# A change to a kernel

A Trainium2 kernel in Tile. Each change is traced through the code before it is run; then its result is given, and at the end why.

## The reference

~~~python
import numpy as np
import jax
import jax.numpy as jnp
def _softmax(x, axis=-1):
    return jax.nn.softmax(x, axis=axis)
def _gelu(x):
    return jax.nn.gelu(x, approximate=True)
def _silu(x):
    return jax.nn.silu(x)
def _sigmoid(x):
    return jax.nn.sigmoid(x)
def _layernorm(x, axis=-1, eps=1e-5):
    m = jnp.mean(x, axis=axis, keepdims=True)
    v = jnp.var(x, axis=axis, keepdims=True)
    return (x - m) / jnp.sqrt(v + eps)
def _scatter_add(tgt, idx, src, axis=0):
    return tgt.at[idx].add(src)
def _segment_sum(src, seg, n):
    return jax.ops.segment_sum(src, seg, n)
kernel_name = 'mk_adj_preln_d2_adj_256_894209'
def setup_inputs(seed: int = 0):
    np.random.seed(seed)
    _w = jnp.asarray
    def _rec_inputs():
        import jax
        import jax.numpy as jnp
        _gk = jax.random.key(seed)
        x = -0.0002928 + 1 * jax.random.normal(jax.random.fold_in(_gk, 1), (16, 1024, 256), jnp.float32)
        _a = jax.random.bernoulli(jax.random.fold_in(_gk, 2), 0.03125, (16, 1024, 1024))
        _a = jnp.logical_or(_a, jnp.eye(1024, dtype=bool))
        adj = _a.astype(jnp.int32)
        return x, adj
    x, adj = _rec_inputs()
    def _L0_gnn_setup():
        import jax, jax.numpy as jnp
        import numpy as np
        B, N, DIN, DOUT, H = (8, 2048, 256, 256, 8)
        HD = DOUT // H
        SCALE = HD ** (-0.5)
        key = jax.random.key(seed)
        ks = jax.random.split(key, 10)
        x = jax.random.normal(ks[0], (B, N, DIN), dtype=jnp.float32)
        adj = jax.random.randint(ks[1], (B, N, N), 0, 2, dtype=jnp.int32)
        eye = jnp.eye(N, dtype=jnp.int32)
        adj = jnp.maximum(adj, eye[None])
        s_in = (2.0 / DIN) ** 0.5
        s_out = (2.0 / DOUT) ** 0.5
        Wq = jax.random.normal(ks[2], (DOUT, DIN), dtype=jnp.float32) * s_in
        Wk = jax.random.normal(ks[3], (DOUT, DIN), dtype=jnp.float32) * s_in
        Wv = jax.random.normal(ks[4], (DOUT, DIN), dtype=jnp.float32) * s_in
        Wo = jax.random.normal(ks[5], (DOUT, DOUT), dtype=jnp.float32) * s_out
        bq = jnp.zeros((DOUT,), jnp.float32)
        bk = jnp.zeros((DOUT,), jnp.float32)
        bv = jnp.zeros((DOUT,), jnp.float32)
        bo = jnp.zeros((DOUT,), jnp.float32)
        return {'x': x, 'adj': adj, 'Wq': Wq, 'bq': bq, 'Wk': Wk, 'bk': bk, 'Wv': Wv, 'bv': bv, 'Wo': Wo, 'bo': bo}
    _L0_gnn_all = _L0_gnn_setup()
    _L0_gnn_in = {k: v for k, v in _L0_gnn_all.items() if k in ('Wq', 'bq', 'Wk', 'bk', 'Wv', 'bv', 'Wo', 'bo', )}
    del _L0_gnn_all
    def _L1_gnn_setup():
        import jax, jax.numpy as jnp
        import numpy as np
        LEAKY_SLOPE = 0.2
        NEG_INF = -9000000000000000.0
        def _edge_scores(h, a_k):
            e = jnp.einsum('bid,bjd->bij', h * a_k[:, 0], h)
            return jax.nn.leaky_relu(e, negative_slope=LEAKY_SLOPE)
        key = jax.random.key(seed)
        k1, k2, k3, k4, k5, k6 = jax.random.split(key, 6)
        B, N, D = (32, 512, 256)
        hidden = jax.random.normal(k1, (B, N, D), dtype=jnp.float32)
        adj = jax.random.randint(k2, (B, N, N), 0, 5, dtype=jnp.int32)
        a_0 = jax.random.normal(k3, (D, 1), dtype=jnp.float32)
        a_1 = jax.random.normal(k4, (D, 1), dtype=jnp.float32)
        a_2 = jax.random.normal(k5, (D, 1), dtype=jnp.float32)
        a_3 = jax.random.normal(k6, (D, 1), dtype=jnp.float32)
        return {'hidden': hidden, 'adj': adj, 'a_0': a_0, 'a_1': a_1, 'a_2': a_2, 'a_3': a_3}
    _L1_gnn_all = _L1_gnn_setup()
    _L1_gnn_in = {k: v for k, v in _L1_gnn_all.items() if k in ('a_0', 'a_1', 'a_2', 'a_3', )}
    del _L1_gnn_all
    return {
        "x": x,
        "adj": adj,
        "L0_gnn_Wq": _L0_gnn_in["Wq"],
        "L0_gnn_bq": _L0_gnn_in["bq"],
        "L0_gnn_Wk": _L0_gnn_in["Wk"],
        "L0_gnn_bk": _L0_gnn_in["bk"],
        "L0_gnn_Wv": _L0_gnn_in["Wv"],
        "L0_gnn_bv": _L0_gnn_in["bv"],
        "L0_gnn_Wo": _L0_gnn_in["Wo"],
        "L0_gnn_bo": _L0_gnn_in["bo"],
        "L1_gnn_a_0": _L1_gnn_in["a_0"],
        "L1_gnn_a_1": _L1_gnn_in["a_1"],
        "L1_gnn_a_2": _L1_gnn_in["a_2"],
        "L1_gnn_a_3": _L1_gnn_in["a_3"],
    }
def reference(x, adj, L0_gnn_Wq, L0_gnn_bq, L0_gnn_Wk, L0_gnn_bk, L0_gnn_Wv, L0_gnn_bv, L0_gnn_Wo, L0_gnn_bo, L1_gnn_a_0, L1_gnn_a_1, L1_gnn_a_2, L1_gnn_a_3):
    import jax
    import jax.numpy as jnp
    def _L0_gnn_ref(x, adj, Wq, bq, Wk, bk, Wv, bv, Wo, bo):
        import jax, jax.numpy as jnp
        import numpy as np
        B, N, DIN, DOUT, H = (8, 2048, 256, 256, 8)
        HD = DOUT // H
        SCALE = HD ** (-0.5)
        b, n, _ = x.shape
        def proj(W, bias):
            y = jnp.einsum('bnf,of->bno', x, W) + bias
            return y.reshape(b, n, H, HD).transpose(0, 2, 1, 3)
        Q, K, V = (proj(Wq, bq), proj(Wk, bk), proj(Wv, bv))
        scores = jnp.einsum('bhnd,bhmd->bhnm', Q, K) * SCALE
        mask = adj[:, None, :, :] == 0
        scores = jnp.where(mask, -jnp.inf, scores)
        attn = jax.nn.softmax(scores, axis=-1)
        attn = jnp.nan_to_num(attn, nan=0.0)
        out = jnp.einsum('bhnm,bhmd->bhnd', attn, V)
        out = out.transpose(0, 2, 1, 3).reshape(b, n, DOUT)
        return jnp.einsum('bno,po->bnp', out, Wo) + bo
    def _L1_gnn_ref(hidden, adj, a_0, a_1, a_2, a_3):
        import jax, jax.numpy as jnp
        import numpy as np
        LEAKY_SLOPE = 0.2
        NEG_INF = -9000000000000000.0
        def _edge_scores(h, a_k):
            e = jnp.einsum('bid,bjd->bij', h * a_k[:, 0], h)
            return jax.nn.leaky_relu(e, negative_slope=LEAKY_SLOPE)
        h = hidden
        e_0 = _edge_scores(h, a_0)
        e_1 = _edge_scores(h, a_1)
        e_2 = _edge_scores(h, a_2)
        e_3 = _edge_scores(h, a_3)
        scores = jnp.where(adj == 1, e_0, NEG_INF)
        scores = jnp.where(adj == 2, e_1, scores)
        scores = jnp.where(adj == 3, e_2, scores)
        scores = jnp.where(adj == 4, e_3, scores)
        alpha = jax.nn.softmax(scores, axis=-1)
        return jnp.einsum('bij,bjd->bid', alpha, h)
    h = jnp.maximum(_layernorm(x, axis=-1), 0.0)
    x = x + _L0_gnn_ref(h, adj, L0_gnn_Wq, L0_gnn_bq, L0_gnn_Wk, L0_gnn_bk, L0_gnn_Wv, L0_gnn_bv, L0_gnn_Wo, L0_gnn_bo)
    h = jnp.maximum(_layernorm(x, axis=-1), 0.0)
    x = x + _L1_gnn_ref(h, adj, L1_gnn_a_0, L1_gnn_a_1, L1_gnn_a_2, L1_gnn_a_3)
    return x
_drawn_inputs = setup_inputs
def setup_inputs(seed=0):
    import zlib
    import numpy as np
    out = dict(_drawn_inputs(seed))
    spreads = {'L0_gnn_bq': (0.0, 0.362),
     'L0_gnn_bk': (0.0, 0.8),
     'L0_gnn_bv': (0.0, 0.1),
     'L0_gnn_bo': (0.0, 0.1)}
    factors = {}
    for name, (base, spread) in spreads.items():
        noise = np.random.default_rng([zlib.crc32(name.encode()), seed]).standard_normal(out[name].shape)
        drawn = base * np.exp(spread * noise) if base else spread * noise
        out[name] = jnp.asarray(drawn.astype(out[name].dtype))
    for name, factor in factors.items():
        out[name] = (out[name] * factor).astype(out[name].dtype)
    return out
~~~

## The kernel

This version passes the check below. Parts that the changes do not touch are left out, as marked.

~~~python
from contextlib import ExitStack
import concourse.bass as bass
import concourse.tile as tile
from concourse import mybir
from concourse.masks import make_identity
from concourse._compat import with_exitstack
F32 = mybir.dt.float32
F32R = mybir.dt.float32r
BF16 = mybir.dt.bfloat16
I32 = mybir.dt.int32
U16 = mybir.dt.uint16
AF = mybir.ActivationFunctionType
ALU = mybir.AluOpType
AX = mybir.AxisListType
P = 128
HEADS = 8
HD = 32
GROUP = 4
N_KINDS = 4
EPS = 1e-5
# ... lines 21 to 27 stand in the diff
    ctx: ExitStack,
    tc: tile.TileContext,
    x: bass.AP,
    adj: bass.AP,
    wq: bass.AP,
# ... lines 33 to 43 left out
    out: bass.AP,
):
    nc = tc.nc
    B, N, D = x.shape
    NT = N // P
# ... lines 49 to 69 stand in the diff
    with nc.allow_non_contiguous_dma(reason="a few hundred elements, once"):
        nc.sync.dma_start(out=bq_t, in_=bq.rearrange("(c p) -> p c", p=P))
        nc.sync.dma_start(out=bk_t, in_=bk.rearrange("(c p) -> p c", p=P))
        for k, a in enumerate((a_0, a_1, a_2, a_3)):
            nc.sync.dma_start(out=a_t[:, :, k], in_=a.rearrange("(c p) o -> p (c o)", p=P))
    bv_t = const.tile([P, D], F32, name="bv_t")
    bo_t = const.tile([P, D], F32, name="bo_t")
    nc.sync.dma_start(out=bv_t, in_=bv.partition_broadcast(P))
    nc.sync.dma_start(out=bo_t, in_=bo.partition_broadcast(P))
    def transposed_weight(w, name):
        rows = work.tile([P, NC, D], F32, tag="p", name=f"{name}_rows", bufs=4)
        nc.sync.dma_start(out=rows, in_=w.rearrange("(c p) f -> p c f", p=P))
        wt = const.tile([P, NC, D], F32, name=name)
        tr = ps_tr.tile([P, 4, P], F32, tag="tr", name=f"{name}_tr")
# ... lines 84 to 92 left out
    def norm_of(mv, n, tag):
# ... lines 94 to 97 left out
        half = small.tile(shape, F32, tag=f"half{tag}")
# ... lines 99 to 103 left out
        for _ in range(3):
# ... lines 105 to 108 left out
            g.tensor_tensor(r, r, sq, ALU.mult)
        shift = small.tile(shape, F32, tag=f"shift{tag}")
        g.tensor_tensor(shift, mv[:, :, 0], r, ALU.mult)
        g.tensor_scalar(shift, shift, -1.0, None, ALU.mult)
        return r, shift
    def stats_of(xt, mv):
        st = small.tile([P, nc.vector.BN_STATS_DIM], F32, tag="bnst")
        nc.vector.bn_stats(out=st, in_=xt)
        nc.vector.bn_aggr(out=mv, in_=st)
    qds, kds, vs, keysets = {}, {}, {}, {}
    class Piece:
# ... lines 120 to 125 stand in the diff
            if tag == "pT":
                return ptp.tile(shape, dtype, tag=tag, name=tag)
            return work.tile(shape, dtype, tag=tag, name=tag, bufs=4 if tag == "p" else bufs)
        def load(self):
            self.x = self.buffer(0, [P, self.n, D])
            nc.sync.dma_start(
                out=self.x, in_=x[self.b, self.cols, :].rearrange("(t p) d -> p t d", p=P)
            )
        def stats(self):
            mv = small.tile([P, self.n, nc.vector.BN_AGGR_DIM], F32, tag=f"mv0{self.n}")
            for t in range(self.n):
                stats_of(self.x[:, t, :], mv[:, t, :])
            self.norm = norm_of(mv, self.n, f"0{self.n}")
        def normed(self):
            r, shift = self.norm
            self.h = self.buffer(1, [P, self.n, D])
            for t in range(self.n):
                nc.scalar.activation(
                    self.h[:, t, :], self.x[:, t, :], AF.Relu,
                    bias=shift[:, t : t + 1], scale=r[:, t : t + 1],
                )
# ... lines 147 to 170 stand in the diff
                    lhsT=wT[:, fc, oc * P : (oc + 1) * P],
                    rhs=self.hT[:, fc, :],
# ... lines 173 to 183 stand in the diff
                lo, ps, bias[:, oc : oc + 1], hi.bitcast(F32), ALU.add, ALU.subtract
            )
# ... lines 186 to 202 stand in the diff
                        ps,
                        lhsT=self.hT[:, fc, t * P : (t + 1) * P],
                        rhs=wvT[:, fc, :],
                        start=(fc == 0),
                        stop=(fc == NC - 1),
                    )
                if self.n > 1:
                    self.biased(t)
        def biased(self, t=0):
# ... lines 212 to 222 stand in the diff
        def __init__(self, b, t):
            self.b, self.t = b, t
            self.rows = slice(t * P, (t + 1) * P)
            self.probs, self.turned = {}, {}
        def load_queries(self):
            self.qt = work.tile([P, HEADS, P], F32R, tag="qt")
            for twice in range(2):
                nc.sync.dma_start(
                    out=self.qt[twice * 2 * HD : (twice + 1) * 2 * HD].bitcast(F32),
                    in_=qds[self.b].rearrange("c r l d n -> (l d) (c r) n")[:, :, self.rows],
                )
        def load(self):
            self.adj = work.tile([P, N], I32, tag="adj")
            nc.sync.dma_start(out=self.adj, in_=adj[self.b, self.rows, :])
# ... lines 237 to 255 stand in the diff
                cols = slice(nh * HALF, (nh + 1) * HALF)
                nc.tensor.matmul(
                    self.ps[:, cols],
                    lhsT=self.qt[:, h, :],
                    rhs=keysets[self.b][h][:, cols],
# ... lines 261 to 263 left out
        def softmax_max(self, h):
            p = work.tile([P, N], F32, tag="p", bufs=4)
            nmx = small.tile([P, 1], F32, tag="nmx")
            nc.vector.tensor_tensor_reduce(
                out=p, in0=self.ps, in1=self.neg, scale=-SCALE, scalar=FLOOR,
                op0=ALU.add, op1=ALU.min, accum_out=nmx,
            )
            self.probs[h] = (p, nmx)
        def softmax_exp(self, h):
            p, nmx = self.probs[h]
            nc.scalar.activation(p, p, AF.Exp, bias=nmx, scale=-1.0, accum_out=self.sums[:, h : h + 1])
        def turn(self, h, half):
# ... lines 276 to 318 stand in the diff
            stats_of(self.x1, mv[:, 0, :])
            self.norm = norm_of(mv, 1, "1")
            if self.t == 0:
# ... lines 322 to 336 stand in the diff
            jj = half * 4 + j
            nc.tensor.transpose(tr[:, j, :], p[:, jj * P : (jj + 1) * P], ident)
        copy(pT[:, half * 4 : half * 4 + 4, :], tr)
    class Edges:
        def __init__(self, b, t):
            self.b, self.t = b, t
            self.rows = slice(t * P, (t + 1) * P)
        def load(self):
# ... lines 345 to 352 stand in the diff
                    self.ha[:, c], h1Ts[self.b][:, c, self.rows], a_t[:, c, 0:1], 0.0, ALU.mult, ALU.add
# ... lines 354 to 360 stand in the diff
                self.e = ps_e.tile([P, N], F32, tag="e", name="e")
            for c in range(NC):
                nc.tensor.matmul(
                    self.e[:, cols],
                    lhsT=self.ha[:, c, :],
                    rhs=h1Ts[self.b][:, c, cols],
                    start=(c == 0),
                    stop=(c == NC - 1),
                )
        def softmax_max(self):
            self.sel = work.tile([P, N], F32, tag="sel", bufs=1)
            top = small.tile([P, 1], F32, tag="top")
            nc.vector.tensor_tensor_reduce(
                out=self.sel, in0=self.e, in1=self.neg, scale=-1.0, scalar=3e38,
                op0=ALU.add, op1=ALU.min, accum_out=top,
            )
            self.nmx = small.tile([P, 1], F32, tag="nmx1")
            nc.vector.scalar_tensor_tensor(self.nmx, top, SLOPE, top, ALU.mult, ALU.min)
            nc.vector.scalar_tensor_tensor(self.sel, self.sel, SLOPE, self.sel, ALU.mult, ALU.min)
        def softmax_exp(self):
            self.total = small.tile([P, 1], F32, tag="total")
            nc.scalar.activation(
                self.sel, self.sel, AF.Exp, bias=self.nmx, scale=-1.0, accum_out=self.total
# ... lines 384 to 393 stand in the diff
            for j in range(half * NT // 2, (half + 1) * NT // 2):
                nc.tensor.matmul(
                    self.o, lhsT=self.pT[:, j, :], rhs=h1s[self.b][:, j, :],
                    start=(j == 0), stop=(j == NT - 1),
                )
        def store(self):
            rec = small.tile([P, 1], F32, tag="rec1")
            nc.vector.reciprocal(rec, self.total)
            ot = work.tile([P, D], F32, tag="ot")
            nc.vector.scalar_tensor_tensor(ot, self.o, rec, self.x1, ALU.mult, ALU.add)
            nc.sync.dma_start(out=out[self.b, self.rows, :], in_=ot)
    def layer_1_of_kinds(b):
        h1 = graph.tile([P, NT, D], F32, tag="h1", name=f"h1g_{b}")
        h1T = graph.tile([P, NC, N], F32, tag="h1T", name=f"h1Tg_{b}")
        for t in range(NT):
            rows = slice(t * P, (t + 1) * P)
            xt = work.tile([P, D], F32, tag="x1")
            nc.sync.dma_start(out=xt, in_=x1ds[b][rows, :])
            mv = small.tile([P, 1, nc.vector.BN_AGGR_DIM], F32, tag="mv1")
# ... lines 413 to 419 stand in the diff
        for t in range(NT):
            rows = slice(t * P, (t + 1) * P)
            at = work.tile([P, N], I32, tag="adj")
# ... lines 423 to 429 stand in the diff
            for k in range(N_KINDS):
                ha = work.tile([P, NC, P], F32, tag="ha")
                for c in range(NC):
                    nc.gpsimd.tensor_scalar(
                        ha[:, c], h1T[:, c, rows], a_t[:, c, k : k + 1], 0.0, ALU.mult, ALU.add
                    )
                is_k = work.tile([P, N], U16, tag="neg")
                nc.vector.tensor_scalar(is_k, code, float(k + 1), None, ALU.is_equal)
                e = ps_e.tile([P, N], F32, tag="e", name="eg")
                for nh in range(N // HALF):
                    cols = slice(nh * HALF, (nh + 1) * HALF)
                    for c in range(NC):
                        nc.tensor.matmul(
                            e[:, cols], lhsT=ha[:, c, :], rhs=h1T[:, c, cols],
                            start=(c == 0), stop=(c == NC - 1),
                        )
                nc.vector.copy_predicated(sel, is_k, e)
            nc.vector.scalar_tensor_tensor(sel, sel, SLOPE, sel, ALU.mult, ALU.max)
            nmx = small.tile([P, 1], F32, tag="nmx1")
            nc.vector.tensor_reduce(nmx, sel, AX.X, ALU.max, negate=True)
            total = small.tile([P, 1], F32, tag="total")
            nc.scalar.activation(sel, sel, AF.Exp, bias=nmx, scale=1.0, accum_out=total)
# ... lines 452 to 458 stand in the diff
            nc.vector.reciprocal(rec, total)
            ot = work.tile([P, D], F32, tag="ot")
            nc.vector.scalar_tensor_tensor(ot, o, rec, xt, ALU.mult, ALU.add)
            nc.sync.dma_start(out=out[b, rows, :], in_=ot)
    def attend_of(s):
        return Attend(*divmod(s, NT)) if 0 <= s < B * NT else None
    def edges_of(s):
        s -= LAG
        return Edges(*divmod(s, NT)) if 0 <= s < B * NT else None
    def piece_of(s):
        s += LEAD
        return Piece(*divmod(s, NT)) if s < B * NT else None
    with tc.manual_schedule():
        first = [Piece(0, 0, 4), Piece(0, 4, 4)]
        piece_was = Piece(1, 0)
        for piece in (*first, piece_was):
            piece.load()
        for piece in (*first, piece_was):
            piece.stats()
            piece.normed()
        for piece in first:
            piece.turn()
        for piece in first:
# ... lines 482 to 504 stand in the diff
                ending, eh = (now, h - 1) if h >= 1 else (was, HEADS - 1)
# ... lines 506 to 616 stand in the diff
            skip_runtime_bounds_check_because="the result of a comparison is 0 or 1",
        )
    with tc.If(found(B) > 0):
        for b in range(B):
            with tc.If(found(b) > 0):
                layer_1_of_kinds(b)
_INS = [
    "x", "adj",
# ... lines 625 to 627 left out
def kernel(**inputs):
# ... lines 629 to 633 left out
    for name in _INS:
        a = np.ascontiguousarray(inputs[name])
        arrays[f"in_{name}"] = a
        args.append(nc.dram_tensor(f"in_{name}", a.shape, mybir.dt.from_np(a.dtype), kind="ExternalInput").ap())
    shape = inputs["x"].shape
    args.append(nc.dram_tensor("out_0", shape, F32, kind="ExternalOutput").ap())
# ... lines 640 to 643 left out
~~~

## The check

Each version is built for the chip and then run in the instruction-level simulator with its race detector on. The run must end, and the outputs must be finite and agree with the reference within bounds. A version can fail by a data race, a semaphore race, a deadlock, NaN or inf, wrong values, a read of memory that it has not written, or a refusal by the build. The simulator fills memory that was never written with NaN and refuses most reads of bytes that still belong to an earlier tile. Tile gives a tile its slot at its first write; tiles of one tag take their slots in the order in which the code first writes them, while other ready work may be reordered; a deadlock over slots is found when the kernel is built.

## Change 1, to the kernel above

~~~diff
--- before.py
+++ after.py
@@ -21,7 +21,7 @@
 SLOPE = 0.2
 NEG_INF = -9000000000000000.0
 MASKED = -1e30
-KIND = 1
+BY_BLOCKS = (0, 2, 4, 6)
 FLOOR = 1e28
 @with_exitstack
 def gnn_kernel(
@@ -49,21 +49,29 @@
     NC = D // P
     SCALE = HD ** (-0.5)
     HALF = 512
+    NB = P // HD
     LAG = NT + 1
     LEAD = NT + 1
     const = ctx.enter_context(tc.tile_pool(name="const", bufs=1))
     graph = ctx.enter_context(tc.tile_pool(name="graph", bufs=2))
     keys = ctx.enter_context(tc.tile_pool(name="keys", bufs=1))
     work = ctx.enter_context(tc.tile_pool(name="work", bufs=2))
-    ptp = ctx.enter_context(tc.tile_pool(name="ptp", bufs=5))
+    ptp = ctx.enter_context(tc.tile_pool(name="ptp", bufs=8))
     dram = ctx.enter_context(tc.tile_pool(name="dram", bufs=2, space=bass.MemoryType.DRAM))
     small = ctx.enter_context(tc.tile_pool(name="small", bufs=4))
     ps_s = ctx.enter_context(tc.tile_pool(name="ps_s", bufs=1, space=bass.MemoryType.PSUM))
     ps_e = ctx.enter_context(tc.tile_pool(name="ps_e", bufs=1, space=bass.MemoryType.PSUM))
     ps_tr = ctx.enter_context(tc.tile_pool(name="ps_tr", bufs=2, space=bass.MemoryType.PSUM))
     ps_acc = ctx.enter_context(tc.tile_pool(name="ps_acc", bufs=2, space=bass.MemoryType.PSUM))
+    banks = [ps_acc.tile([P, 2, D], F32, tag=f"acc{i}", name=f"acc{i}", bufs=1) for i in range(2)]
+    places = [banks[i % 2][:, i // 2, :] for i in range(4)]
+    def place(width):
+        places.append(places.pop(0))
+        return places[-1][:, :width]
     ident = const.tile([P, P], F32, name="ident")
     make_identity(nc, ident)
+    less_half = const.tile([P, 1], F32, name="less_half")
+    nc.vector.memset(less_half, -0.5)
     bq_t = const.tile([P, NC], F32, name="bq_t")
     bk_t = const.tile([P, NC], F32, name="bk_t")
     a_t = const.tile([P, NC, N_KINDS], F32, name="a_t")
@@ -120,6 +128,7 @@
         def __init__(self, b, first, n=1):
             self.b, self.first, self.n = b, first, n
             self.cols = slice(first * P, (first + n) * P)
+            self.projected, self.halved = [], []
             self.tags = ("xin", "h0", "hT", "hi", "lo") if n == 1 else ("adj", "pT", "qt", "p", "p")
         def buffer(self, i, shape, dtype=F32, bufs=2):
             tag = self.tags[i]
@@ -147,24 +156,30 @@
         def turn(self):
             self.hT = self.buffer(2, [P, NC, self.n * P])
             for c in range(NC):
-                if c == 0 or self.n > 1:
-                    tr = ps_acc.tile([P, NC if self.n == 1 else self.n, P], F32, tag="acc", name="trn0")
+                if self.n > 1:
+                    tr = ps_tr.tile([P, self.n, P], F32, tag="tr", name="trn0")
+                elif c == 0:
+                    tr = place(NC * P).rearrange("p (c n) -> p c n", c=NC)
                 for t in range(self.n):
                     nc.tensor.transpose(
                         tr[:, c if self.n == 1 else t, :], self.h[:, t, c * P : (c + 1) * P], ident
                     )
                 if self.n > 1:
                     nc.scalar.copy(self.hT[:, c, :], tr.rearrange("p t n -> p (t n)"))
-            if self.n == 1:
-                nc.scalar.copy(self.hT, tr)
+            self.h_ps = tr
+        def turned(self):
+            nc.scalar.copy(self.hT, self.h_ps)
         def project(self, which, oc):
             wT, bias = ((wkT, bk_t), (wqT, bq_t))[which]
             b, w = self.b, self.n * P
             if b not in kds:
-                kds[b] = dram.tile([NC, GROUP, 2, 2, HD, N], F32, tag="kd", name=f"kd_{b}")
+                kds[b] = dram.tile([NC, GROUP, 2, HD, N], F32, tag="kd", name=f"kd_{b}")
             if b not in qds and which == 1:
                 qds[b] = dram.tile([NC, GROUP, 2, HD, N], F32, tag="qd", name=f"qd_{b}")
-            ps = ps_acc.tile([P, w], F32, tag="acc", name="proj")
+            if self.n > 1:
+                ps = ps_tr.tile([P, w], F32, tag="tr", name="proj")
+            else:
+                ps = place(w)
             for fc in range(NC):
                 nc.tensor.matmul(
                     ps,
@@ -173,11 +188,14 @@
                     start=(fc == 0),
                     stop=(fc == NC - 1),
                 )
-            hi = self.buffer(3, [P, w], F32R, 4)
+            self.projected.append((which, oc, ps, bias))
+        def high(self):
+            which, oc, ps, bias = self.projected.pop(0)
+            hi = self.buffer(3, [P, self.n * P], F32R, 4)
             nc.scalar.activation(hi, ps, AF.Identity, bias=bias[:, oc : oc + 1])
-            self.projected = (which, oc, ps, bias, hi)
+            self.halved.append((which, oc, ps, bias, hi))
         def split(self):
-            which, oc, ps, bias, hi = self.projected
+            which, oc, ps, bias, hi = self.halved.pop(0)
             b, w = self.b, self.n * P
             lo = self.buffer(4, [P, w], F32R, 4)
             nc.vector.scalar_tensor_tensor(
@@ -186,17 +204,14 @@
             for part, src in enumerate((hi, lo)):
                 rows = src.bitcast(F32)
                 queue = nc.scalar if self.n > 1 and part == 1 else nc.sync
-                if which == 0:
-                    for twice in range(2):
-                        queue.dma_start(out=kds[b][oc, :, part, twice, :, self.cols], in_=rows)
-                else:
-                    queue.dma_start(out=qds[b][oc, :, part, :, self.cols], in_=rows)
+                halves = (kds, qds)[which][b]
+                queue.dma_start(out=halves[oc, :, part, :, self.cols], in_=rows)
         def values(self):
             b = self.b
             if b not in vs:
                 vs[b] = graph.tile([P, NT, D], F32, tag="v", name=f"v_{b}")
             for t in range(self.n):
-                ps = ps_acc.tile([P, D], F32, tag="acc", name="vproj")
+                ps = place(D)
                 self.vproj = ps
                 for fc in range(NC):
                     nc.tensor.matmul(
@@ -212,11 +227,26 @@
             nc.vector.tensor_tensor(vs[self.b][:, self.first + t, :], self.vproj, bv_t, ALU.add)
     def load_key(b, h):
         kt = keys.tile([P, N], F32R, tag=f"k{h}", name=f"k{h}_{b}")
-        nc.sync.dma_start(
-            out=kt.bitcast(F32),
-            in_=kds[b][h // GROUP, h % GROUP].rearrange("l w d n -> (l w d) n"),
+        halves = kds[b][h // GROUP, h % GROUP]
+        for part in range(2):
+            nc.sync.dma_start(
+                out=kt[part * 2 * HD : (part + 1) * 2 * HD].bitcast(F32),
+                in_=halves[part].unsqueeze(0).to_broadcast([2, HD, N]),
+            )
+        keysets.setdefault(b, {})[h] = kt
+    def blocks_of(p, inner="q"):
+        blocks = work.tile([P, NB, NT * HD], F32, tag="blocks")
+        order = "p b (j q) -> p b j q" if inner == "q" else "p b (q j) -> p b j q"
+        nc.vector.transpose(
+            blocks.rearrange(order, j=NT), p.rearrange("p (j k b) -> p b j k", j=NT, b=NB)
         )
-        keysets.setdefault(b, {})[h] = kt
+        return blocks
+    def placed(blocks, pT):
+        for a in range(NB):
+            nc.sync.dma_start(
+                out=pT[:, a * NT * HD : (a + 1) * NT * HD], in_=blocks[a * HD : (a + 1) * HD]
+            )
+        return pT
     h1s, h1Ts, x1ds = {}, {}, {}
     kinds_seen = const.tile([P, B * NT], F32, name="kinds_seen")
     class Attend:
@@ -237,19 +267,16 @@
             self.xb = work.tile([P, D], F32, tag="xb")
             nc.sync.dma_start(out=self.xb, in_=x[self.b, self.rows, :])
         def mask(self):
-            code = work.tile([P, N], BF16, tag="code0", bufs=1)
-            nc.gpsimd.tensor_scalar(code, self.adj, 5.0, -1.0, ALU.min, ALU.max)
+            self.neg = work.tile([P, N], BF16, tag="neg")
+            nc.gpsimd.tensor_scalar(self.neg, self.adj, 0.0, MASKED, ALU.is_equal, ALU.mult)
             nc.gpsimd.tensor_tensor(self.xb, self.xb, bo_t, ALU.add)
-            self.code = code
+            self.sums = small.tile([P, HEADS], F32, tag="sums")
         def flag(self):
-            return kinds_seen[:, self.b * NT + self.t : self.b * NT + self.t + 1]
-        def mask_scores(self):
-            code = self.code
-            nc.vector.tensor_reduce(self.flag(), code, AX.X, ALU.max)
-            self.neg = work.tile([P, N], BF16, tag="neg")
-            nc.vector.tensor_scalar(self.neg, code, 0.0, MASKED, ALU.is_equal, ALU.mult)
-            self.sums = small.tile([P, HEADS], F32, tag="sums")
-            self.oT = work.tile([P, NC, P], F32, tag="oT")
+            i = self.b * NT + self.t
+            nc.scalar.activation(
+                self.adj.bitcast(F32), self.adj, AF.Square, bias=less_half,
+                accum_out=kinds_seen[:, i : i + 1],
+            )
         def scores(self, h):
             self.ps = ps_s.tile([P, N], F32, tag="s", name="s")
             for nh in range(N // HALF):
@@ -276,43 +303,49 @@
             if half == 0:
                 self.turned[h] = ptp.tile([P, NT, P], F32, tag="pT", name="pT")
             turn_half(self.probs[h][0], self.turned[h], half)
-        def reciprocals(self, g):
-            rec = small.tile([P, GROUP], F32, tag="rec")
-            nc.vector.tensor_scalar(rec, self.sums[:, g * GROUP : (g + 1) * GROUP], 1e-30, None, ALU.max)
+        def turn_blocks(self, h):
+            self.blocks = blocks_of(self.probs[h][0])
+        def place_blocks(self, h):
+            pT = placed(self.blocks, ptp.tile([P, N], F32, tag="pT", name="pT"))
+            self.turned[h] = pT.rearrange("p (a j q) -> p j a q", a=NB, j=NT)
+        def reciprocals(self):
+            rec = small.tile([P, HEADS], F32, tag="rec")
+            nc.vector.tensor_scalar(rec, self.sums, 1e-30, None, ALU.max)
             nc.vector.reciprocal(rec, rec)
-            self.wide = work.tile([P, GROUP, HD], F32, tag="wide", bufs=1)
-            nc.vector.tensor_copy(self.wide, rec.unsqueeze(2).to_broadcast([P, GROUP, HD]))
+            self.wide = work.tile([P, HEADS, HD], F32, tag="wide", bufs=1)
+            nc.gpsimd.tensor_copy(self.wide, rec.unsqueeze(2).to_broadcast([P, HEADS, HD]))
         def turn_reciprocals(self):
-            wide = self.wide
-            tr = ps_acc.tile([P, P], F32, tag="acc", name="trr")
-            nc.tensor.transpose(tr, wide.rearrange("p g d -> p (g d)"), ident)
-            self.recT = work.tile([P, P], F32, tag="recT", bufs=1)
-            nc.scalar.copy(self.recT, tr)
-        def combine(self, g):
-            heads = range(g * GROUP, (g + 1) * GROUP)
-            self.o = ps_acc.tile([P, P], F32, tag="acc", name="o")
-            for j in range(NT):
-                for h in heads:
-                    r = slice((h % GROUP) * HD, (h % GROUP + 1) * HD)
-                    nc.tensor.matmul(
-                        self.o[r, :],
-                        lhsT=vs[self.b][:, j, h * HD : (h + 1) * HD],
-                        rhs=self.turned[h][:, j, :],
-                        start=(j == 0),
-                        stop=(j == NT - 1),
-                    )
-        def combined(self, g):
-            nc.vector.tensor_tensor(self.oT[:, g, :], self.o, self.recT, ALU.mult)
+            self.rec_ps = place(NC * P).rearrange("p (c n) -> p c n", c=NC)
+            for g in range(NC):
+                heads = self.wide[:, g * GROUP : (g + 1) * GROUP, :]
+                nc.tensor.transpose(self.rec_ps[:, g, :], heads.rearrange("p g d -> p (g d)"), ident)
+        def turned_reciprocals(self):
+            self.recT = work.tile([P, NC, P], F32, tag="recT", bufs=1)
+            nc.scalar.copy(self.recT, self.rec_ps)
+        def combine(self):
+            self.o = place(NC * P).rearrange("p (c n) -> p c n", c=NC)
+            for g in range(NC):
+                for j in range(NT):
+                    for r in range(GROUP):
+                        h = g * GROUP + r
+                        pT = self.turned[h]
+                        nc.tensor.matmul(
+                            self.o[r * HD : (r + 1) * HD, g, :],
+                            lhsT=vs[self.b][:, j, h * HD : (h + 1) * HD],
+                            rhs=pT[:, j],
+                            start=(j == 0),
+                            stop=(j == NT - 1),
+                        )
+        def combined(self):
+            self.oT = work.tile([P, NC, P], F32, tag="oT")
+            nc.vector.tensor_tensor(self.oT, self.o, self.recT, ALU.mult)
         def output(self):
-            self.y = ps_acc.tile([P, D], F32, tag="acc", name="y")
+            self.y = place(D)
             for g in range(NC):
                 nc.tensor.matmul(
                     self.y, lhsT=self.oT[:, g, :], rhs=woT[:, g, :], start=(g == 0), stop=(g == NC - 1)
                 )
         def residual(self):
-            if self.t == 0:
-                h1s[self.b] = graph.tile([P, NT, D], F32, tag="h1", name=f"h1_{self.b}")
-                h1Ts[self.b] = graph.tile([P, NC, N], F32, tag="h1T", name=f"h1T_{self.b}")
             self.x1 = work.tile([P, D], F32, tag="x1")
             nc.vector.tensor_tensor(self.x1, self.y, self.xb, ALU.add)
             mv = small.tile([P, 1, nc.vector.BN_AGGR_DIM], F32, tag="mv1")
@@ -322,15 +355,20 @@
                 x1ds[self.b] = dram.tile([N, D], F32, tag=f"x1d{self.b}", name=f"x1d_{self.b}", bufs=1)
             nc.sync.dma_start(out=x1ds[self.b][self.rows, :], in_=self.x1)
         def normed(self):
+            if self.t == 0:
+                h1s[self.b] = graph.tile([P, NT, D], F32, tag="h1", name=f"h1_{self.b}")
+                h1Ts[self.b] = graph.tile([P, NC, N], F32, tag="h1T", name=f"h1T_{self.b}")
             r, shift = self.norm
             nc.scalar.activation(
                 h1s[self.b][:, self.t, :], self.x1, AF.Relu, bias=shift[:, 0:1], scale=r[:, 0:1]
             )
         def turn_normed(self):
-            tr = ps_acc.tile([P, NC, P], F32, tag="acc", name="trn")
+            tr = place(NC * P).rearrange("p (c n) -> p c n", c=NC)
             for c in range(NC):
                 nc.tensor.transpose(tr[:, c, :], h1s[self.b][:, self.t, c * P : (c + 1) * P], ident)
-            nc.scalar.copy(h1Ts[self.b][:, :, self.rows], tr)
+            self.h1_ps = tr
+        def turned_normed(self):
+            nc.scalar.copy(h1Ts[self.b][:, :, self.rows], self.h1_ps)
     def turn_half(p, pT, half, copy=nc.scalar.copy):
         tr = ps_tr.tile([P, 4, P], F32, tag="tr", name="trp")
         for j in range(4):
@@ -345,8 +383,6 @@
             self.adj = work.tile([P, N], I32, tag="adj")
             nc.sync.dma_start(out=self.adj, in_=adj[self.b, self.rows, :])
         def prepare(self):
-            self.code = work.tile([P, N], BF16, tag="code1", bufs=1)
-            nc.gpsimd.tensor_scalar(self.code, self.adj, 5.0, 0.0, ALU.min, ALU.max)
             self.ha = work.tile([P, NC, P], F32, tag="ha")
             for c in range(NC):
                 nc.gpsimd.tensor_scalar(
@@ -354,7 +390,7 @@
                 )
         def mask(self):
             self.neg = work.tile([P, N], BF16, tag="neg1", bufs=1)
-            nc.vector.tensor_scalar(self.neg, self.code, float(KIND), MASKED, ALU.not_equal, ALU.mult)
+            nc.gpsimd.tensor_scalar(self.neg, self.adj, 0.0, MASKED, ALU.is_equal, ALU.mult)
         def score(self, nh):
             cols = slice(nh * HALF, (nh + 1) * HALF)
             if nh == 0:
@@ -384,10 +420,11 @@
             )
             self.x1 = work.tile([P, D], F32, tag="x1b")
             nc.sync.dma_start(out=self.x1, in_=x1ds[self.b][self.rows, :])
-        def turn(self, half):
-            if half == 0:
-                self.pT = ptp.tile([P, NT, P], F32, tag="pT1", name="pT1", bufs=1)
-            turn_half(self.sel, self.pT, half, nc.vector.tensor_copy)
+        def turn_blocks(self):
+            self.blocks = blocks_of(self.sel, "j")
+        def place_blocks(self):
+            pT = placed(self.blocks, ptp.tile([P, N], F32, tag="pT1", name="pT1", bufs=1))
+            self.pT = pT.rearrange("p (n j) -> p j n", j=NT)
         def gather(self, half):
             if half == 0:
                 self.o = ps_e.tile([P, D], F32, tag="e", name="o1")
@@ -413,7 +450,7 @@
             stats_of(xt, mv[:, 0, :])
             r, shift = norm_of(mv, 1, "1")
             nc.scalar.activation(h1[:, t, :], xt, AF.Relu, bias=shift[:, 0:1], scale=r[:, 0:1])
-            tr = ps_acc.tile([P, NC, P], F32, tag="acc", name="trn")
+            tr = place(NC * P).rearrange("p (c n) -> p c n", c=NC)
             for c in range(NC):
                 nc.tensor.transpose(tr[:, c, :], h1[:, t, c * P : (c + 1) * P], ident)
             nc.scalar.copy(h1T[:, :, rows], tr)
@@ -423,7 +460,7 @@
             nc.sync.dma_start(out=at, in_=adj[b, rows, :])
             xt = work.tile([P, D], F32, tag="x1b")
             nc.sync.dma_start(out=xt, in_=x1ds[b][rows, :])
-            code = work.tile([P, N], BF16, tag="code1", bufs=1)
+            code = work.tile([P, N], BF16, tag="neg1", bufs=1)
             nc.gpsimd.tensor_scalar(code, at, 5.0, 0.0, ALU.min, ALU.max)
             sel = work.tile([P, N], F32, tag="sel", bufs=1)
             nc.vector.memset(sel, NEG_INF)
@@ -452,7 +489,7 @@
             pT = ptp.tile([P, NT, P], F32, tag="pT1", name="pT1g", bufs=1)
             for half in range(2):
                 turn_half(sel, pT, half)
-            o = ps_acc.tile([P, D], F32, tag="acc", name="og")
+            o = place(D)
             for j in range(NT):
                 nc.tensor.matmul(o, lhsT=pT[:, j, :], rhs=h1[:, j, :], start=(j == 0), stop=(j == NT - 1))
             rec = small.tile([P, 1], F32, tag="rec1")
@@ -482,23 +519,23 @@
             for which in range(2):
                 for oc in range(NC):
                     piece.project(which, oc)
+                    piece.high()
                     piece.split()
         for piece in first:
             piece.values()
-        now, edge, piece = attend_of(0), None, piece_of(0)
+        now, edge, edge_was, piece = attend_of(0), None, None, piece_of(0)
         now.load_queries()
         for h in range(HEADS):
             load_key(0, h)
         now.load()
         now.mask()
-        now.mask_scores()
         piece.load()
         piece_was.turn()
+        piece_was.turned()
         for oc in range(NC):
             piece_was.project(0, oc)
-            piece_was.split()
         was = None
-        for s in range(B * NT + LAG):
+        for s in range(B * NT + LAG + 1):
             b, t = divmod(s, NT)
             nxt, edge_nxt, piece_nxt = attend_of(s + 1), edges_of(s + 1), piece_of(s + 1)
             for h in range(HEADS):
@@ -506,111 +543,127 @@
                 turning, th = (now, h - 2) if h >= 2 else (was, HEADS + h - 2)
                 if now:
                     now.scores(h)
-                    if t == NT - 1 and b + 1 < B:
-                        load_key(b + 1, h)
-                if h == 0 and piece_was and s > 0:
+                    if h >= 2 and t == NT - 1 and b + 1 < B:
+                        load_key(b + 1, h - 2)
+                    if h < 2 and t == 0 and b > 0:
+                        load_key(b, HEADS - 2 + h)
+                if h == 0 and piece_was:
+                    piece_was.high()
+                    piece_was.high()
                     piece_was.split()
-                if h in (1, 2) and piece_was:
+                if h == 1 and piece_was:
                     piece_was.split()
-                if h == 4 and piece_was:
+                if h == 1 and was:
+                    was.reciprocals()
+                if h == 3 and was:
+                    was.combined()
+                if h in (5, 6) and piece_was:
+                    piece_was.split()
+                if h == 6 and piece_was:
                     piece_was.biased()
-                if h == 6 and piece:
-                    piece.split()
-                if h == 1 and was:
-                    was.reciprocals(1)
-                if h == 3 and was:
-                    was.combined(1)
-                if h == 5 and now:
-                    now.reciprocals(0)
-                if h == 7 and now:
-                    now.combined(0)
+                if h == 7 and edge_was:
+                    edge_was.store()
                 if now:
                     now.softmax_max(h)
                 if ending:
                     ending.softmax_exp(eh)
-                if turning:
+                if turning and th in BY_BLOCKS:
+                    turning.turn_blocks(th)
+                elif turning:
                     turning.turn(th, 0)
-                if h < 2 and edge:
-                    edge.score(h)
-                if h == 2 and was:
-                    was.turn_reciprocals()
-                if h == 3 and was:
-                    was.output()
-                if h == 4 and edge:
-                    edge.turn(0)
-                if h == 5 and edge:
-                    edge.gather(0)
-                if h == 6 and now:
-                    now.turn_reciprocals()
-                if h == 7 and edge:
-                    edge.gather(1)
-                if turning:
                     turning.turn(th, 1)
-                if h < 2 and piece_was:
-                    piece_was.project(1, h)
-                if h == 2 and was:
-                    was.combine(1)
-                if h == 3 and piece_was:
-                    piece_was.values()
-                if h == 4 and edge:
-                    edge.turn(1)
-                if h == 4 and piece:
-                    piece.turn()
-                if h == 5 and piece:
-                    piece.project(0, 0)
-                if h == 6 and now:
-                    now.combine(0)
-                if h == 7 and was:
-                    was.turn_normed()
-                if h == 7 and piece:
-                    piece.project(0, 1)
-                if h == 0 and piece:
-                    piece.stats()
-                if h == 2 and edge:
-                    edge.softmax_max()
-                if h == 2 and piece:
-                    piece.normed()
-                if h == 3 and edge:
-                    edge.softmax_exp()
-                if h == 3 and was:
-                    was.residual()
-                if h == 6 and was:
-                    was.normed()
-                if h == 7 and edge:
-                    edge.store()
+                if h == 0:
+                    if edge:
+                        edge.score(0)
+                    if turning:
+                        turning.place_blocks(th)
                 if h == 1:
+                    if edge:
+                        edge.score(1)
+                    if piece:
+                        piece.stats()
                     if edge_nxt:
                         edge_nxt.load()
+                if h == 2:
+                    if was:
+                        was.turn_reciprocals()
+                        was.turned_reciprocals()
+                        was.combine()
+                    if edge:
+                        edge.softmax_max()
+                    if now:
+                        now.flag()
+                    if turning:
+                        turning.place_blocks(th)
+                if h == 3:
+                    if was:
+                        was.output()
+                        was.residual()
+                    if piece:
+                        piece.normed()
+                    if edge_nxt:
+                        edge_nxt.prepare()
+                        edge_nxt.mask()
                     if nxt:
                         nxt.load()
-                if h == 2:
+                if h == 4:
+                    if edge_was:
+                        edge_was.gather(0)
+                    if piece_was:
+                        piece_was.project(1, 0)
+                    if edge:
+                        edge.softmax_exp()
+                    if piece_was:
+                        piece_was.high()
+                    if turning:
+                        turning.place_blocks(th)
+                    if nxt:
+                        nxt.load_queries()
+                if h == 5:
+                    if piece_was:
+                        piece_was.project(1, 1)
+                        piece_was.high()
+                        piece_was.values()
+                    if nxt:
+                        nxt.mask()
                     if piece_nxt:
                         piece_nxt.load()
-                    if edge_nxt:
-                        edge_nxt.prepare()
-                if h == 4:
-                    if edge_nxt:
-                        edge_nxt.mask()
-                    if nxt:
-                        nxt.mask()
-                if h == 5 and nxt:
-                    nxt.load_queries()
-                if h == 6 and nxt:
-                    nxt.mask_scores()
+                if h == 6:
+                    if piece:
+                        piece.turn()
+                        piece.turned()
+                    if edge_was:
+                        edge_was.gather(1)
+                    if was:
+                        was.normed()
+                    if turning:
+                        turning.place_blocks(th)
+                if h == 7:
+                    if piece:
+                        piece.project(0, 0)
+                        piece.project(0, 1)
+                    if was:
+                        was.turn_normed()
+                        was.turned_normed()
+                    if edge:
+                        edge.turn_blocks()
+                        edge.place_blocks()
             was, now = now, nxt
-            edge = edge_nxt
+            edge_was, edge = edge, edge_nxt
             piece_was, piece = piece, piece_nxt
         seen = small.tile([P, B], F32, tag="seen", bufs=1)
         nc.vector.tensor_reduce(seen, kinds_seen.rearrange("p (b t) -> p b t", t=NT), AX.X, ALU.max)
-        seen_d = dram.tile([P, B], F32, tag="seen_d", name="seen_d", bufs=1)
-        nc.sync.dma_start(out=seen_d, in_=seen)
-        row = small.tile([1, P, B], F32, tag="row", bufs=1)
-        nc.sync.dma_start(out=row, in_=seen_d.rearrange("p b -> (p b)").unsqueeze(0))
+        turned = ps_tr.tile([B, P], F32, tag="tr", name="seenT")
+        nc.tensor.transpose(turned, seen, ident)
+        most = small.tile([B, 1], F32, tag="most", bufs=1)
+        nc.vector.tensor_reduce(most, turned, AX.X, ALU.max)
+        row = ps_tr.tile([1, B], F32, tag="tr", name="row")
+        nc.tensor.transpose(row, most, ident[:B, :B])
         top = small.tile([1, B + 1], F32, tag="tops", bufs=1)
-        nc.vector.tensor_reduce(top[:, :B], row.rearrange("o p b -> o b p"), AX.X, ALU.max)
+        nc.vector.tensor_copy(top[:, :B], row)
         nc.vector.tensor_reduce(top[:, B : B + 1], top[:, :B], AX.X, ALU.max)
         other = small.tile([1, B + 1], I32, tag="other", bufs=1)
-        nc.vector.tensor_scalar(other, top, KIND + 0.5, None, ALU.is_gt)
+        nc.vector.tensor_scalar(other, top, N / 4 + 1.0, None, ALU.is_gt)
     def found(i):
         return nc.values_load(
             other[0:1, i : i + 1], min_val=0, max_val=1,
~~~

### Trace

1. Hunks in order.
- Constants: `KIND` goes, `BY_BLOCKS = (0, 2, 4, 6)` arrives.
- Pools: `ptp` goes from 5 to 8 slots. Tiles `acc0`, `acc1` (one bank each) are cut into four `places` that rotate. `less_half` is new.
- Piece: `turn`/`turned`, `project`/`high`/`split` with lists; `kd` loses its `twice` dimension.
- `load_key`: two DMAs per head with a broadcast source. `blocks_of` and `placed` are new.
- Attend: mask on gpsimd, `flag` on the Scalar engine over `adj` in place, block turning, one `combine` for both groups, `h1` tiles created in `normed`.
- Edges: mask from `adj`, block turning, gather one step later.
- Schedule: rewritten, one extra step, `edge_was` added.
- Tail: the maximum over partitions by two transposes; threshold `N / 4 + 1.0`.

2. Key layout. The old rows were "(l w d)": hi, hi, lo, lo. The new `kt[part * 2 * HD : ...]` takes `halves[part]` broadcast to [2, 32, N], which is hi, hi in 0..63 and lo, lo in 64..127. `qt` holds hi, lo twice. The products are the same.

3. Block turning, by hand. Input "p (j k b) -> p b j k" has column j*128+k*4+b. The Trainium skill (VectorE, the three transpose paths) says the engine transposes 32×32 blocks independently. So `blocks[32a+k, b, j, q]` = p[32a+q, j*128+4k+b]. `placed` sends source [32, 4, 256] to dest [128, 256] in element order, so dest partition is 4k+b = m and pT[m, a, j, q] = p[32a+q, 128j+m]. The view "p (a j q) -> p j a q" gives column 32a+q at `[:, j]`, the query. For edges the inner order is (q j), flat index 256a+8q+j = 8n+j, matching "p (n j) -> p j n". The source's later dims stay within one partition; dim 0 carries the partitions. DMAs with unequal shapes and equal counts already appear in the `kds` store, [4, 32, w] from [128, w]. The matmul's `rhs` is [128, 4, 32] against out [32, 128]; counts agree at 128, though whether the builder compares ranks is not printed.

4. Do two users of one place overlap? Order of `place` calls in a steady step: h2 rec (1), o (2); h3 y (3); h4 q0 (4); h5 q1 (5), v (6); h6 hT (7); h7 k0 (8), k1 (9), trn (10). A place returns after four calls. rec, y, hT, trn are read at once. o is read at the top of h3, before call 6. q0 is read by `split` at h5 before call 8; q1 at h6 before call 9; v at h6 before call 10. k0 and k1 are read in h0 and h1 of the next step, before its first call at h2. Before the loop, hT, k0, k1 are followed by no call until h4 of s=0. Each read precedes the reuse in code, so tracked dependencies order them.

5. Do groups sharing a bank clear each other's bits? The PSUM page says a first matmul clears bits, not data, over bank × quadrant. Every projection issues fc=0,1 together. In `combine`, quadrant r gets j=0..7 for g=0, finished before g=1 starts at that quadrant; r interleaves over different quadrants only. Nothing else on the PE comes between. Engine-against-PE accesses to the two halves fall in one tensor, whose same-bank pairs are serialized. Banks total 2+2+2+2 = 8.

6. pT slots. In a step, heads 0..5 are placed by h=7 (th = h-2), head 6 at h0 and head 7 at h1 of the next: eight live. `was.combine()` stands at h2 before `turning.place_blocks(th)` for head 0. Slots are freed in time. h and th pair: h0→6, h2→0, h4→2, h6→4, all in `BY_BLOCKS`.

7. Other slots.
- `adj` (2): attend load h3, edge load h1; the flag at h2 and the edge mask at h3 both precede `nxt.load()` at h3.
- `xb`: `was.residual()` precedes that same load.
- `pT1` (1): written h7, last read by `gather(1)` at h6.
- `ps_e` (1): e until h2, o1 h4 to the store at h7, next e at h0.
- `neg1` (1): read h2, rewritten h3. `sel` (1): h2 to h7.
- `x1b` (2): written h4, stored h7 of the next step.
- `h1` (2): graph b+2 is first written at s=8b+17, h6, after `edge_was.gather(1)` of graph b's last edge in the same branch; this closes by code order.
- `v`: graph 2 is written at s=8, h6, after combine of step 7 at h2.
- `blocks` (2): each place follows its turn. No slot waits on later code.

8. Data before use. At s=7, `split` of piece 15's K runs at h0 and h1, and `load_key(1, 0)` at h2. Keys 6 and 7 come at s=8, h0 and h1, before scores 6. Key h-2 was last read by scores(h-2). List pops: two highs and a split at h0, a split at h1, h4 high then h5 split, h5 high then h6 split; both lists end empty. `sums` head 7 is written at h0, `reciprocals` at h1. Edge scores at s=8b+9 follow `turned_normed` of t=7 at s=8b+8. The last edge is edge at s=B*NT+8 and stored at B*NT+9, inside the longer range.

9. The flag. With adj in {0, 1}, each (a-0.5)² is 0.25, sum 256, below 257. One 2 or -1 gives 258. Sums are exact in fp32. The write over `adj` follows the gpsimd mask read in code, and nobody reads `adj` later. Every `kinds_seen` column is written for s = 0..127. Transposes: [128,16]→[16,128], then [16,1]→[1,16] with `ident[:B, :B]`; shapes agree. Masking `adj == 0` equals `!= 1` for these inputs.

10. Space, in bytes. const about 11392; graph 49152; keys 32768; work: p 16384, qt, adj and blocks 24576, twelve tags of 2048 = 24576, neg and sel 8192, wide and recT 2048, total 75776; ptp 8*4096+4096 = 36864. Sum 205952. small is about 4000 with the hidden `norm_of` tags estimated; the 8 KiB `row` is gone. About 209950 against about 208 KiB: it fits by some 3 KB, though the hidden tags leave it slightly open.

11. Operands. gpsimd touches only SBUF: the masks, and `wide` from `rec`. The Scalar engine reads int32 and writes fp32, with a [P,1] bias set by memset. The vector transpose is SBUF to SBUF with 4-D patterns; the Trainium skill does not say whether fp32 is refused there.

12. Weighing. No ordering or value fault was found. The residual risks are builder rules on the 4-D transpose or 3-D `rhs`, and the narrow space margin. The riskiest new access is the hand-rotated PSUM places, closed by the read-before-fourth-call count of step 4. The forecast is a pass.

Verdict before the run: it passes the check (chance of passing: 80 in 100).

### Result

The version passed the check. It also gave the right result on a Trainium2 chip.

## Why change 1 passed

A near version produced NaN or inf:

~~~text
NonfiniteError: kd_1_440 has 8192 nan elements, 12.5%
~~~

From that version to this one:

~~~diff
--- before.py
+++ after.py
@@ -544,6 +544,8 @@
                 if now:
                     now.scores(h)
-                    if t == NT - 1 and b + 1 < B:
-                        load_key(b + 1, h)
+                    if h >= 2 and t == NT - 1 and b + 1 < B:
+                        load_key(b + 1, h - 2)
+                    if h < 2 and t == 0 and b > 0:
+                        load_key(b, HEADS - 2 + h)
                 if h == 0 and piece_was:
                     piece_was.high()
~~~

The place most easily broken is the key prefetch for the next graph. At s = 7 `piece_was` is piece 15, the last 128 columns of graph 1. Its two K projections leave for DRAM only in that step: `split` at h = 0 stores oc 0 (heads 0 to 3), `split` at h = 1 stores oc 1 (heads 4 to 7).

The near version called `load_key(b + 1, h)` at h = 0, above that `split` in the code. One of its DMAs covers [2, 32, 1024] = 65536 elements. The 128 unwritten columns are 2·32·128 = 8192 of them, 12.5%, exactly what the message gives for `kd_1_440`.

`if h >= 2 and t == NT - 1 and b + 1 < B` with `load_key(b + 1, h - 2)` starts after both splits. Heads 6 and 7 follow at h = 0 and 1 of the next step, before `scores(6)`. Each load also follows the last `scores` on that single-slot key.

The earlier kernel could load at h safely: oc 0 was stored at h = 6 of the step before, and oc 1 at h = 0.

The deciding rule is in the code and the message: a tracked dependency reaches only a write already traced, and unwritten DRAM reads as NaN.

The trace in hindsight. Step 8 decided it: it places the splits of piece 15 at h = 0 and 1 and `load_key(1, 0)` at h = 2, the very order the near version lacked. 

Recounted: step 4's four-call reuse, step 6's eight live pT tiles, step 9's 256, 257 and 258, and step 10's 205952 bytes all agree.

Step 10 rested on an estimate of the left-out `norm_of` tags. The accepted build settles that it fits. It also settles step 3's doubt about the 3-D `rhs` and step 11's about the fp32 vector transpose with 4-D patterns; the correct chip result supports both.

To carry over. When a change delays the stores of a producer inside a pipelined step, list for the last piece of each graph the h at which each part reaches DRAM, and check that every prefetch of that part stands later in the code.
